# Moving one more value-chunk low-part split from VectorE to GpSimd in the cross-attention phase, with the loops around it re-spaced

A Trainium2 kernel in raw Bass, reviewed for correctness before it was run.

## The reference

~~~python
import numpy as np
import jax
import jax.numpy as jnp
def _softmax(x, axis=-1):
    return jax.nn.softmax(x, axis=axis)
def _gelu(x):
    return jax.nn.gelu(x, approximate=True)
def _silu(x):
    return jax.nn.silu(x)
def _sigmoid(x):
    return jax.nn.sigmoid(x)
def _layernorm(x, axis=-1, eps=1e-05):
    m = jnp.mean(x, axis=axis, keepdims=True)
    v = jnp.var(x, axis=axis, keepdims=True)
    return (x - m) / jnp.sqrt(v + eps)
def _scatter_add(tgt, idx, src, axis=0):
    return tgt.at[idx].add(src)
def _segment_sum(src, seg, n):
    return jax.ops.segment_sum(src, seg, n)
kernel_name = 'mk_perceiver_d1_seqx_r4_c975f2'
def setup_inputs(seed: int=0):
    np.random.seed(seed)
    _w = jnp.asarray
    def _rec_inputs():
        import jax
        import jax.numpy as jnp
        _rk = jax.random.key(seed)
        x = -0.0003929 + 0.9999 * jax.random.normal(jax.random.fold_in(_rk, 1), (1, 256, 256), jnp.float32)
        _lenS = 256 - jax.random.randint(jax.random.fold_in(_rk, 7), (1,), 0, max(1, 256 // 4) + 1, jnp.int32)
        _lenS2 = 4096 - jax.random.randint(jax.random.fold_in(_rk, 8), (1,), 0, max(1, 4096 // 4) + 1, jnp.int32)
        _ctx_1024P = jax.random.normal(jax.random.fold_in(_rk, 11), (1, 16, 256), jnp.float32)
        _ctx_1024c = jax.random.dirichlet(jax.random.fold_in(_rk, 511), 0.3 * jnp.ones((16,), jnp.float32), (1, 4096))
        _ctx_1024t = jnp.einsum('bsk,bkd->bsd', _ctx_1024c, _ctx_1024P)
        _ctx_1024t = _ctx_1024t * jax.lax.rsqrt(jnp.mean(jnp.square(_ctx_1024t)) + 1e-12) * 0.953939
        ctx_1024 = 2.81802e-05 + 1.00001 * (_ctx_1024t + 0.3 * jax.random.normal(jax.random.fold_in(_rk, 611), (1, 4096, 256), jnp.float32))
        return (x, ctx_1024)
    x, ctx_1024 = _rec_inputs()
    def _L0_xattn_setup():
        import jax, jax.numpy as jnp
        import numpy as np
        B, SQ, SV, D = (8, 512, 512, 256)
        key = jax.random.key(seed)
        kq, kv = jax.random.split(key)
        query = jax.random.normal(kq, (B, SQ, D), dtype=jnp.float32)
        value = jax.random.normal(kv, (B, SV, D), dtype=jnp.float32)
        return {'query': query, 'value': value}
    _L0_xattn_all = _L0_xattn_setup()
    _L0_xattn_in = {k: v for k, v in _L0_xattn_all.items() if k in ()}
    del _L0_xattn_all
    def _L0_attn_setup():
        import math
        import jax, jax.numpy as jnp
        import numpy as np
        N_EMBD = 256
        N_HEAD = 16
        HEAD_DIM = N_EMBD // N_HEAD
        def alibi_slopes(n_heads):
            start = 2.0 ** (-2.0 ** (-(math.log2(n_heads) - 3)))
            return np.array([start * start ** i for i in range(n_heads)], dtype=np.float32)
        key = jax.random.key(seed)
        k1, k2, k3 = jax.random.split(key, 3)
        B, T, C = (2, 512, N_EMBD)
        x = jax.random.normal(k1, (B, T, C), dtype=jnp.float32)
        w_attn = jax.random.normal(k2, (3 * C, C), dtype=jnp.float32) * (1.0 / math.sqrt(C))
        w_proj = jax.random.normal(k3, (C, C), dtype=jnp.float32) * (1.0 / math.sqrt(C))
        return {'x': x, 'w_attn': w_attn, 'w_proj': w_proj}
    _L0_attn_all = _L0_attn_setup()
    _L0_attn_in = {k: v for k, v in _L0_attn_all.items() if k in ('w_attn', 'w_proj')}
    del _L0_attn_all
    def _L0_ffn_setup():
        import jax, jax.numpy as jnp
        import numpy as np
        B, T, C, H, E = (4, 512, 256, 512, 8)
        CAPACITY_FACTOR = 1.0
        key = jax.random.key(seed)
        ks = jax.random.split(key, 5)
        scale = 0.02
        return {'x': jax.random.normal(ks[0], (B, T, C), dtype=jnp.float32), 'Wg': jax.random.normal(ks[1], (E, C), dtype=jnp.float32) * scale, 'W1': jax.random.normal(ks[2], (E, H, C), dtype=jnp.float32) * scale, 'W2': jax.random.normal(ks[3], (E, C, H), dtype=jnp.float32) * scale, 'W3': jax.random.normal(ks[4], (E, H, C), dtype=jnp.float32) * scale}
    _L0_ffn_all = _L0_ffn_setup()
    _L0_ffn_in = {k: v for k, v in _L0_ffn_all.items() if k in ('Wg', 'W1', 'W2', 'W3')}
    del _L0_ffn_all
    return {'x': x, 'ctx_1024': ctx_1024, 'L0_attn_w_attn': _L0_attn_in['w_attn'], 'L0_attn_w_proj': _L0_attn_in['w_proj'], 'L0_ffn_Wg': _L0_ffn_in['Wg'], 'L0_ffn_W1': _L0_ffn_in['W1'], 'L0_ffn_W2': _L0_ffn_in['W2'], 'L0_ffn_W3': _L0_ffn_in['W3']}
def reference(x, ctx_1024, L0_attn_w_attn, L0_attn_w_proj, L0_ffn_Wg, L0_ffn_W1, L0_ffn_W2, L0_ffn_W3):
    import jax
    import jax.numpy as jnp
    def _L0_xattn_ref(query, value):
        import jax, jax.numpy as jnp
        import numpy as np
        B, SQ, SV, D = (8, 512, 512, 256)
        scores = jnp.einsum('bqd,bkd->bqk', query, value)
        distribution = jax.nn.softmax(scores, axis=-1)
        attention = jnp.einsum('bqk,bkd->bqd', distribution, value)
        return attention
    def _L0_attn_ref(x, w_attn, w_proj):
        import math
        import jax, jax.numpy as jnp
        import numpy as np
        N_EMBD = 256
        N_HEAD = 16
        HEAD_DIM = N_EMBD // N_HEAD
        def alibi_slopes(n_heads):
            start = 2.0 ** (-2.0 ** (-(math.log2(n_heads) - 3)))
            return np.array([start * start ** i for i in range(n_heads)], dtype=np.float32)
        B, T, C = x.shape
        H, D = (N_HEAD, HEAD_DIM)
        qkv = x @ w_attn.T
        q, k, v = jnp.split(qkv, 3, axis=-1)
        q = q.reshape(B, T, H, D).transpose(0, 2, 1, 3)
        k = k.reshape(B, T, H, D).transpose(0, 2, 1, 3)
        v = v.reshape(B, T, H, D).transpose(0, 2, 1, 3)
        att = jnp.einsum('bhqd,bhkd->bhqk', q, k) * (1.0 / math.sqrt(D))
        pos = jnp.arange(T)
        rel = pos[None, :] - pos[:, None]
        slopes = jnp.asarray(alibi_slopes(H))[:, None, None]
        causal = rel <= 0
        bias = jnp.where(causal, slopes * rel, -jnp.inf)
        att = att + bias[None]
        att = jax.nn.softmax(att, axis=-1)
        y = jnp.einsum('bhqk,bhkd->bhqd', att, v)
        y = y.transpose(0, 2, 1, 3).reshape(B, T, C)
        return y @ w_proj.T
    def _L0_ffn_ref(x, Wg, W1, W2, W3):
        import jax, jax.numpy as jnp
        import numpy as np
        B, T, C, H, E = (4, 512, 256, 512, 8)
        CAPACITY_FACTOR = 1.0
        b, t, c = x.shape
        e = Wg.shape[0]
        n = b * t
        capacity = max(1, int(CAPACITY_FACTOR * n / e))
        x_flat = x.reshape(n, c)
        scores = (x_flat @ Wg.T).T
        top_vals, token_idx = jax.lax.top_k(scores, capacity)
        token_w = jax.nn.softmax(top_vals, axis=-1)
        xg = x_flat[token_idx]
        h = jax.nn.silu(jnp.einsum('eic,ehc->eih', xg, W1)) * jnp.einsum('eic,ehc->eih', xg, W3)
        y = jnp.einsum('eih,ech->eic', h, W2) * token_w[..., None]
        out = jnp.zeros_like(x_flat).at[token_idx.reshape(-1)].add(y.reshape(-1, c))
        return out.reshape(b, t, c)
    x = x + _L0_xattn_ref(_layernorm(x, axis=-1), ctx_1024)
    x = x + _L0_attn_ref(_layernorm(x, axis=-1), L0_attn_w_attn, L0_attn_w_proj)
    x = x + _L0_ffn_ref(_layernorm(x, axis=-1), L0_ffn_Wg, L0_ffn_W1, L0_ffn_W2, L0_ffn_W3)
    return x
_drawn_inputs = setup_inputs
def setup_inputs(seed=0):
    import zlib
    import numpy as np
    out = dict(_drawn_inputs(seed))
    spreads = {}
    factors = {'L0_ffn_Wg': 8.0, 'L0_ffn_W1': 8.0, 'L0_ffn_W2': 8.0, 'L0_ffn_W3': 8.0}
    for name, (base, spread) in spreads.items():
        noise = np.random.default_rng([zlib.crc32(name.encode()), seed]).standard_normal(out[name].shape)
        drawn = base * np.exp(spread * noise) if base else spread * noise
        out[name] = jnp.asarray(drawn.astype(out[name].dtype))
    for name, factor in factors.items():
        out[name] = (out[name] * factor).astype(out[name].dtype)
    return out
~~~

## The kernel before

This version passed the check below.

Parts that the change does not touch are left out, as marked.

~~~python
import math
from contextlib import ExitStack
import concourse.bass as bass
import concourse.mybir as mybir
FP32 = mybir.dt.float32
FP32R = mybir.dt.float32r
ALU = mybir.AluOpType
ACT = mybir.ActivationFunctionType
AX = mybir.AxisListType
P = 128
T, C, S = 256, 256, 4096
TB, KC = T // P, C // P
CH = 512
NCH = S // CH
NT = CH // P
NH, HD = 16, 16
NG = NH // 4
HPT = P // HD
NO = NH // HPT
E, H, CAP = 8, 512, 32
KH = H // P
EG = E // 4
EPS = 1e-5
MASKED = -1e30
TAKEN = -3e38
SLOPES = [2.0 ** (-0.5 * (h + 1)) for h in range(NH)]
WARM_BEFORE_NORM_0 = 9
WARM_BEFORE_NORM_2 = 8
WARM_PER_ROUND = 4
S_TILES = [(i, b) for i in range(NCH - 3) for b in range(TB)] + [(i, b) for b in range(TB) for i in range(NCH - 3, NCH)]
P_TILES = [(0, 0), (1, 0)] + [t for i in range(2, NCH) for t in ((i, 0), (i - 2, 1))] + [(NCH - 2, 1), (NCH - 1, 1)]
S_AT = {t: n for n, t in enumerate(S_TILES)}
P_AT = {t: n for n, t in enumerate(P_TILES)}
SB, PB, KB = 4, 3, 4
POOL_V_LO = 2
def units(n):
    g, kind = n // 3, n % 3
    return (g, 0, range(0, 4), P) if kind == 0 else (g, 1, range(2 * kind - 2, 2 * kind), 2 * P)
NU = 3 * NG
VECTOR_COPIES = (0, 3, 6, 8, 9)
def build(nc, x, ctx_t, ctx_v, w_qkv, w_proj, w_gate, w_up, w_down, out):
    es = ExitStack()
    with es:
        def sem(name):
            return es.enter_context(nc.semaphore(name))
        cursor = [(nc.sbuf_base + 63) // 64 * 64]
        def at(name, shape, offset, dtype=FP32):
            return nc.alloc_sbuf_tensor_at(name, shape, dtype, offset=offset)
        def region(size):
            first = cursor[0]
            cursor[0] += (size * 4 + 63) // 64 * 64
            return first
        def sb(name, shape, dtype=FP32):
            return at(name, shape, region(math.prod(shape[1:])), dtype)
        x_sb = sb("x_sb", [P, TB, C])
        wqkv_sb = sb("wqkv_sb", [P, KC, 3 * C])
        wproj_sb = sb("wproj_sb", [P, NO, C])
        wg_sb = sb("wg_sb", [P, KC, E])
        ident = sb("ident", [P, P])
        power = sb("power", [P, 1])
        headmask = sb("headmask", [P, HPT])
        slot_no = sb("slot_no", [P, CAP])
        ones_row = sb("ones_row", [E, T])
        stats = sb("stats", [P, TB, 6])
        meanvar = sb("meanvar", [P, TB, 2])
        vareps = sb("vareps", [P, TB])
        rstd = sb("rstd", [P, TB])
        xn = sb("xn", [P, TB, C])
        xnT = sb("xnT", [P, KC, T])
        chunkneg = sb("chunkneg", [P, TB, NCH])
        negmax = sb("negmax", [P, TB])
        rdenom = sb("rdenom", [P, TB])
        q_hi = sb("q_hi", [P, KC, T], FP32R)
        q_lo = sb("q_lo", [P, KC, T], FP32R)
        up_first = region(4 * 2 * KC * H)
        wup_lo = at("wup_lo", [P, 4, 2, KC, H], up_first)
        v_in = at("v_in", [P, NCH, NT, C], up_first)
        v_lo = at("v_lo", [P, NCH, NT, C], up_first, FP32R)
        up_last = region(4 * 2 * KC * H)
        wup_hi = at("wup_hi", [P, 4, 2, KC, H], up_last)
        scores_sb = at("scores_sb", [P, TB, NCH, CH], up_last)
        wup_of = [wup_lo, wup_hi]
        down = region(E * KH * C)
        wdn_sb = at("wdn_sb", [P, E, KH, C], down)
        k_in = at("k_in", [P, KB, KC, CH], down)
        k_lo = at("k_lo", [P, KB, KC, CH], down, FP32R)
        k_hi = at("k_hi", [P, KB, KC, CH], down + KB * KC * CH * 4, FP32R)
        split_probs = region(2 * PB * CH)
        p_hi = at("p_hi", [P, PB, NT, P], split_probs, FP32R)
        p_lo = at("p_lo", [P, PB, NT, P], split_probs + PB * CH * 4, FP32R)
        room = region(NCH * NT * (C + 2))
        v_hi = at("v_hi", [P, NCH, NT, C + 2], room, FP32R)
        over_v_first = room
        over_v = [over_v_first]
        def carve(name, shape, region_at):
            first = region_at[0]
            region_at[0] += (math.prod(shape[1:]) * 4 + 63) // 64 * 64
            return at(name, shape, first)
        kM = carve("kM", [P, NH, T], over_v)
        k_plain = carve("k_plain", [P, 2, T], over_v)
        q_T = carve("q_T", [P, 2, T], over_v)
        aprobs = carve("aprobs", [P, 3, 512], over_v)
        biased = carve("biased", [P, 3, 512], over_v)
        assert over_v[0] <= room + NCH * NT * (C + 2) * 4
        room = region(NH * 3 * P)
        bias = at("bias", [P, NH, 3 * P], room)
        over_bias = [room]
        over_bias_end = cursor[0]
        aprobsT = sb("aprobsT", [P, 2, 4, 3, P])
        y_T = sb("y_T", [P, NO, T])
        UW = 32 * NH // 2
        vpad = sb("vpad", [P, TB, 2 * (UW + HD)])
        v_slots = [vpad[:, b].rearrange("p (u n) -> p u n", u=2)[:, :, 0:UW].rearrange(
            "p u (m d) -> p u m d", d=32)[:, :, :, 0:HD] for b in range(TB)]
        nmax = sb("nmax", [P, NU, 4])
        asum = sb("asum", [P, NO, TB, 4, 2])
        rsum = sb("rsum", [P, NO, TB, HPT])
        rwide = sb("rwide", [P, TB, HPT, HD])
        r_T = at("r_T", [P, NO, T], split_probs + PB * CH * 4)
        over_v = [over_v_first]
        rel = sb("rel", [P, 3 * P])
        scores = carve("scores", [E, T], over_v)
        work = carve("work", [E, T], over_v)
        expd = carve("expd", [E, T], over_v)
        taken = carve("taken", [E, T], over_v)
        place = carve("place", [E, 2, T], over_v)
        top = sb("top", [E, CAP])
        negtop = sb("negtop", [E, 1])
        wsum = sb("wsum", [E, 1])
        pw = sb("pw", [P, TB * E])
        xn_hi, xn_lo = (q[:, :, :].rearrange("p k t -> p (k t)").rearrange("p (b c) -> p b c", b=TB)
                        for q in (q_hi, q_lo))
        onehot = p_hi[:, 0].rearrange("p n q -> p (n q)").rearrange("p (b n) -> p b n", b=TB)
        weighted = carve("weighted", [P, TB, E * CAP], over_bias)
        scatter = carve("scatter", [P, EG, TB, P], over_bias)
        xg_T = carve("xg_T", [P, KC, E * CAP], over_bias)
        act = carve("act", [P, EG, H], over_bias)
        h_T = carve("h_T", [P, EG, KH, P], over_bias)
        y_e = carve("y_e", [P, EG, C], over_bias)
        x_out = carve("x_out", [P, TB, C], over_bias)
        assert over_bias[0] <= over_bias_end
        assert cursor[0] <= 229368, cursor[0]
        banks = [es.enter_context(nc.psum_tensor(f"bank{i}", [P, 512], FP32)) for i in range(8)]
        s_bank, t_bank, o_bank = banks[0:4], [banks[4], banks[5], banks[0]], banks[6:8]
        ln_ps = [banks[2 + b][:, 0:C].rearrange("p (k t) -> p k t", k=KC) for b in range(TB)]
        k_ps, q_ps = ([banks[i][:, 0:C].rearrange("p (m t) -> p m t", m=2) for i in pair] for pair in ((1, 6), (0, 5)))
        v_ps = [banks[i][:, 0:C] for i in (4, 3)]
        as_bank = [banks[0], banks[1], banks[6]]
        at_bank = [banks[7], banks[2]]
        y_ps, r_ps = ([bank[:, at:at + P] for bank in banks[4:6]] for at in (0, P))
        proj_ps = [banks[3][:, 0:C], banks[0][:, 0:C]]
        router_ps = banks[0][0:E, 0:T]
        place_ps = [banks[1][:, 0:TB * E], banks[4][:, 0:TB * E]]
        xg_ps = [banks[3][:, 0:E * CAP], banks[2][:, 0:E * CAP]]
        scatter_ps = banks[0][:, :].rearrange("p (g b t) -> p g b t", g=EG, b=TB)
        up_ps = [[banks[4], banks[5]], [banks[6], banks[7]]]
        hT_ps = [banks[1], banks[0]]
        down_ps = [banks[2][:, 0:C], banks[3][:, 0:C]]
        moe_ps = [banks[4][:, 0:C], banks[5][:, 0:C]]
        x_loaded = sem("x_loaded")
        k_loaded = [sem(f"k_loaded{j}") for j in range(KB)]
        v_loaded = [sem(f"v_loaded{j}") for j in range(NCH)]
        wqkv_loaded = sem("wqkv_loaded")
        wproj_loaded = sem("wproj_loaded")
        wg_loaded = sem("wg_loaded")
        wup_loaded = [sem(f"wup_loaded{g}") for g in range(EG)]
        wdn_loaded = [sem(f"wdn_loaded{g}") for g in range(EG)]
        out_stored = sem("out_stored")
        const_step = sem("const_step")
        ident_ready = sem("ident_ready")
        power_ready = sem("power_ready")
        consts_ready = sem("consts_ready")
        dve_step = sem("dve_step")
        vareps_ready = sem("vareps_ready")
        rstd_ready = sem("rstd_ready")
        xn_ready = sem("xn_ready")
        xnT_in_psum = sem("xnT_in_psum")
        xnT_ready = sem("xnT_ready")
        q_hi_ready = sem("q_hi_ready")
        q_lo_ready = sem("q_lo_ready")
        k_hi_ready = sem("k_hi_ready")
        k_lo_ready = sem("k_lo_ready")
        v_ones_ready = sem("v_ones_ready")
        v_hi_ready = sem("v_hi_ready")
        v_lo_ready = sem("v_lo_ready")
        scores_in_psum = sem("scores_in_psum")
        scores_kept_s = sem("scores_kept_s")
        chunkmax_ready = sem("chunkmax_ready")
        negmax_ready = sem("negmax_ready")
        probs_ready = sem("probs_ready")
        probsT_in_psum = sem("probsT_in_psum")
        p_hi_ready = sem("p_hi_ready")
        p_lo_ready = sem("p_lo_ready")
        values_ready = sem("values_ready")
        qkv_in_psum = sem("qkv_in_psum")
        q_ready = sem("q_ready")
        k_plain_ready = sem("k_plain_ready")
        vpad_ready = sem("vpad_ready")
        rel_step = sem("rel_step")
        rel_ready = sem("rel_ready")
        bias_ready = sem("bias_ready")
        vzero_ready = sem("vzero_ready")
        kM_ready = [sem(f"kM_ready{g}") for g in range(NG)]
        rwide_ready = sem("rwide_ready")
        ascores_ready = sem("ascores_ready")
# ... lines 206 to 252 left out
            for i in range(KB, NCH):
                sync.wait_ge(scores_in_psum, S_AT[i - KB, 1] + 1)
                sync.dma_start(k_in[:, i % KB], ctx_t[i]).then_inc(k_loaded[i % KB], 16)
                sync.dma_start(v_in[:, i - KB], ctx_v[i - KB]).then_inc(v_loaded[i - KB], 16)
            for i in range(NCH - KB, NCH):
                sync.dma_start(v_in[:, i], ctx_v[i]).then_inc(v_loaded[i], 16)
            sync.dma_start(wqkv_sb[:, :, :], w_qkv).then_inc(wqkv_loaded, 16)
            sync.dma_start(wproj_sb[:, :, :], w_proj).then_inc(wproj_loaded, 16)
            sync.dma_start(wg_sb[:, :, :], w_gate).then_inc(wg_loaded, 16)
            sync.wait_ge(scores_in_psum, TB * NCH)
            for g in range(EG):
                sync.dma_start(wdn_sb[:, 4 * g:4 * g + 4], w_down[:, 4 * g:4 * g + 4]).then_inc(wdn_loaded[g], 16)
            sync.wait_ge(probsT_in_psum, TB * NCH)
            sync.dma_start(wup_hi[:, :, :, :, :], w_up[:, 4:8]).then_inc(wup_loaded[1], 16)
            sync.wait_ge(values_ready, TB * NCH)
            sync.dma_start(wup_lo[:, :, :, :, :], w_up[:, 0:4]).then_inc(wup_loaded[0], 16)
            for b in range(TB):
                sync.wait_ge(x_final, b + 1)
                sync.dma_start(out[:, b], x_out[:, b]).then_inc(out_stored, 16)
            sync.wait_ge(out_stored, 16 * TB)
        @block.gpsimd
        def _(pool):
            nc.gpsimd.memset(ident[:, :], 0.0).then_inc(const_step, 1)
            nc.gpsimd.memset(power[:, :], -0.5).then_inc(power_ready, 1)
            pool.wait_ge(const_step, 1)
            nc.gpsimd.affine_select(out=ident[:, :], in_=ident[:, :], compare_op=ALU.not_equal, fill=1.0, base=0,
                                    pattern=[[-1, P]], channel_multiplier=1).then_inc(ident_ready, 1)
            def rstd_of(n, b):
                pool.wait_ge(vareps_ready, TB * n + b + 1)
                nc.gpsimd.tensor_tensor(rstd[:, b:b + 1], vareps[:, b:b + 1], power[:, :],
                                        ALU.pow).then_inc(rstd_ready, 1)
            pool.wait_ge(power_ready, 1)
            for b in range(TB):
                rstd_of(0, b)
            nc.gpsimd.iota(rel[:, 0:2 * P], pattern=[[1, 2 * P]], base=-P, channel_multiplier=-1,
                           allow_small_or_imprecise_dtypes=True).then_inc(rel_step, 1)
            nc.gpsimd.iota(rel[:, 2 * P:], pattern=[[1, P]], base=0, channel_multiplier=-1,
                           allow_small_or_imprecise_dtypes=True).then_inc(rel_step, 1)
            pool.wait_ge(rel_step, 2)
            nc.gpsimd.affine_select(out=rel[:, 0:2 * P], in_=rel[:, 0:2 * P], compare_op=ALU.is_ge, fill=MASKED,
                                    base=P, pattern=[[-1, 2 * P]], channel_multiplier=1).then_inc(rel_ready, 1)
            nc.gpsimd.affine_select(out=rel[:, 2 * P:], in_=rel[:, 2 * P:], compare_op=ALU.is_ge, fill=MASKED,
                                    base=0, pattern=[[-1, P]], channel_multiplier=1).then_inc(rel_ready, 1)
            nc.gpsimd.memset(headmask[:, :], 1.0).then_inc(const_step, 1)
            nc.gpsimd.memset(ones_row[:, :], 1.0).then_inc(consts_ready, 1)
            nc.gpsimd.iota(slot_no[:, :], pattern=[[1, CAP]], base=1, channel_multiplier=0,
                           allow_small_or_imprecise_dtypes=True).then_inc(consts_ready, 1)
            pool.wait_ge(const_step, 2)
            nc.gpsimd.affine_select(out=headmask[:, :], in_=headmask[:, :], compare_op=ALU.is_ge, fill=0.0, base=0,
                                    pattern=[[-HD, HPT]], channel_multiplier=1).then_inc(const_step, 1)
            pool.wait_ge(const_step, 3)
            nc.gpsimd.affine_select(out=headmask[:, :], in_=headmask[:, :], compare_op=ALU.is_ge, fill=0.0,
                                    base=HD - 1, pattern=[[HD, HPT]],
                                    channel_multiplier=-1).then_inc(consts_ready, 1)
            nc.gpsimd.memset(vpad[:, :, :], 0.0).then_inc(vzero_ready, 1)
            nc.gpsimd.memset(v_hi[:, :, :, C:C + 1].bitcast(FP32), 1.0).then_inc(v_ones_ready, 1)
            nc.gpsimd.memset(v_hi[:, :, :, C + 1:C + 2].bitcast(FP32), 0.0).then_inc(v_ones_ready, 1)
            def bias_heads(first, end):
                for h in range(first, end):
                    nc.gpsimd.tensor_scalar(bias[:, h], rel[:, :], SLOPES[h], None, ALU.mult).then_inc(bias_ready, 1)
            def split_v_hi(i):
                pool.wait_ge(v_loaded[i], 16)
                nc.gpsimd.tensor_copy(v_hi[:, i, :, 0:C], v_in[:, i]).then_inc(v_hi_ready, 1)
            def split_v_lo(i):
                pool.wait_ge(v_hi_ready, i + 1)
                nc.gpsimd.tensor_tensor(v_lo[:, i], v_in[:, i], v_hi[:, i, :, 0:C].bitcast(FP32),
                                        ALU.subtract).then_inc(v_lo_ready, 1)
            pool.wait_ge(rel_ready, 2)
            bias_heads(0, 2)
            for i in range(POOL_V_LO):
                split_v_hi(i)
                split_v_lo(i)
            for i in range(POOL_V_LO, NCH):
                split_v_hi(i)
                bias_heads(2 * i - 2, 2 * i)
            bias_heads(2 * NCH - 2, NH)
            for b in range(TB):
                rstd_of(1, b)
            pool.wait_ge(consts_ready, 3)
            for g in (1, 3):
                for b in range(TB):
                    pool.wait_ge(k_plain_ready, b + 1)
                    cols = slice(b * P, (b + 1) * P)
                    for h in range(4 * g, 4 * g + 4):
                        nc.gpsimd.tensor_scalar(kM[:, h, cols], k_plain[:, h // HPT, cols],
                                                headmask[:, h % HPT:h % HPT + 1], None,
                                                ALU.mult).then_inc(kM_ready[g], 1)
            for b in range(TB):
                rstd_of(2, b)
            pool.wait_ge(xn_hi_ready, 1)
            nc.gpsimd.tensor_tensor(xn_lo, xn[:, :, :], xn_hi.bitcast(FP32), ALU.subtract).then_inc(xn_lo_ready, 1)
            pool.wait_ge(onehot_ready, TB)
            pool.wait_ge(pw_ready, 1)
            nc.gpsimd.tensor_tensor(weighted[:, :, :].rearrange("p b (e j) -> p (b e) j", j=CAP),
                                    onehot.rearrange("p b (e j) -> p (b e) j", j=CAP).bitcast(FP32),
                                    pw[:, :].unsqueeze(2).to_broadcast([P, TB * E, CAP]),
                                    ALU.mult).then_inc(weighted_ready, 1)
        @block.vector
        def _(dve):
            steps = [0]
            def step(ins):
                steps[0] += 1
                ins.then_inc(dve_step, 1)
                dve.wait_ge(dve_step, steps[0])
            def norm_stats(b):
                step(nc.vector.bn_stats(stats[:, b], x_sb[:, b]))
                step(nc.vector.bn_aggr(meanvar[:, b], stats[:, b]))
                nc.vector.tensor_scalar(vareps[:, b:b + 1], meanvar[:, b, 1:2], EPS, None,
                                        ALU.add).then_inc(vareps_ready, 1)
            def norm_apply(n, b):
                dve.wait_ge(rstd_ready, TB * n + b + 1)
                nc.vector.tensor_scalar(xn[:, b], x_sb[:, b], meanvar[:, b, 0:1], rstd[:, b:b + 1], ALU.subtract,
                                        ALU.mult).then_inc(xn_ready, 1)
            dve.wait_ge(x_loaded, 16)
            for b in range(TB):
                norm_stats(b)
            for b in range(TB):
                norm_apply(0, b)
            dve.wait_ge(k_hi_ready, 1)
            for k in range(KC):
                nc.vector.tensor_tensor(k_lo[:, 0, k], k_in[:, 0, k], k_hi[:, 0, k].bitcast(FP32),
                                        ALU.subtract).then_inc(k_lo_ready, 1)
                b = k
                dve.wait_ge(q_hi_ready, b + 1)
                cols = slice(b * P, (b + 1) * P)
                nc.vector.tensor_tensor(q_lo[:, :, cols], ln_ps[b], q_hi[:, :, cols].bitcast(FP32),
                                        ALU.subtract).then_inc(q_lo_ready, 1)
            def split_k_lo(i):
                dve.wait_ge(k_hi_ready, i + 1)
                nc.vector.tensor_tensor(k_lo[:, i % KB], k_in[:, i % KB], k_hi[:, i % KB].bitcast(FP32),
                                        ALU.subtract).then_inc(k_lo_ready, 2)
            def split_v_lo(i):
                dve.wait_ge(v_lo_ready, i)
                dve.wait_ge(v_hi_ready, i + 1)
                nc.vector.tensor_tensor(v_lo[:, i], v_in[:, i], v_hi[:, i, :, 0:C].bitcast(FP32),
                                        ALU.subtract).then_inc(v_lo_ready, 1)
            def chunk_max(i, b):
                n = S_AT[i, b]
                dve.wait_ge(scores_kept_s, n + 1)
                nc.vector.tensor_reduce(chunkneg[:, b, i:i + 1], scores_sb[:, b, i], AX.X, ALU.max,
                                        negate=True).then_inc(chunkmax_ready, 1)
            def row_max(b):
                dve.wait_ge(chunkmax_ready, S_AT[NCH - 1, b] + 1)
                nc.vector.tensor_reduce(negmax[:, b:b + 1], chunkneg[:, b], AX.X, ALU.min).then_inc(negmax_ready, 1)
            def lo_of(i, b):
                h = P_AT[i, b]
                dve.wait_ge(p_hi_ready, h + 1)
                nc.vector.tensor_tensor(p_lo[:, h % PB].rearrange("p n q -> p (n q)"), t_bank[h % PB][:, :],
                                        p_hi[:, h % PB].rearrange("p n q -> p (n q)").bitcast(FP32),
                                        ALU.subtract).then_inc(p_lo_ready, 1)
            def add_attention(b):
                dve.wait_ge(values_ready, P_AT[NCH - 1, b] + 1)
                step(nc.vector.reciprocal(rdenom[:, b:b + 1], o_bank[b][:, C:C + 1]))
                step(nc.vector.scalar_tensor_tensor(x_sb[:, b], o_bank[b][:, 0:C], rdenom[:, b:b + 1], x_sb[:, b],
                                                    ALU.mult, ALU.add))
            for i in range(NCH - 3):
                split_k_lo(i + 1)
                for b in range(TB):
                    chunk_max(i, b)
            for i in range(NCH - 3, NCH):
                if i < NCH - 1:
                    split_k_lo(i + 1)
                chunk_max(i, 0)
            row_max(0)
            chunk_max(NCH - 3, 1)
            lo_of(*P_TILES[0])
            chunk_max(NCH - 2, 1)
            chunk_max(NCH - 1, 1)
            row_max(1)
            lo_of(*P_TILES[1])
            for i in range(2, NCH):
                split_v_lo(i)
                for h in (2 * i - 2, 2 * i - 1):
                    lo_of(*P_TILES[h])
            lo_of(*P_TILES[TB * NCH - 2])
            add_attention(0)
            norm_stats(0)
            lo_of(*P_TILES[TB * NCH - 1])
            norm_apply(1, 0)
            add_attention(1)
            norm_stats(1)
            norm_apply(1, 1)
            dve.wait_ge(consts_ready, 3)
            def mask_k(g, b):
                dve.wait_ge(k_plain_ready, b + 1)
                cols = slice(b * P, (b + 1) * P)
                for h in range(4 * g, 4 * g + 4):
                    nc.vector.tensor_scalar(kM[:, h, cols], k_plain[:, h // HPT, cols],
                                            headmask[:, h % HPT:h % HPT + 1], None, ALU.mult).then_inc(kM_ready[g], 1)
            def bias_unit(n):
                g, b, heads, keys = units(n)
                dve.wait_ge(ascores_ready, n + 1)
                dve.wait_ge(bias_ready, 4 * (g + 1))
                if n >= 3:
                    dve.wait_ge(aprobs_ready, n - 2)
                for m, j in enumerate(heads):
                    at = (1 - b) * 2 * P
                    last = nc.vector.tensor_tensor_reduce(
                        out=biased[:, n % 3, m * keys:(m + 1) * keys], in0=as_bank[n % 3][:, m * keys:(m + 1) * keys],
                        in1=bias[:, 4 * g + j, at:at + keys], scale=-1.0, scalar=-MASKED, op0=ALU.add, op1=ALU.min,
                        accum_out=nmax[:, n, m:m + 1])
                last.then_inc(biased_ready, 1)
            def copy_transposed(n):
                dve.wait_ge(aprobsT_in_psum, n + 1)
                if n >= 6:
                    dve.wait_ge(y_in_psum, TB * (n // 3 - 2) + (1 if n % 3 == 0 else 2))
                nc.vector.tensor_copy(*transposed(n)).then_inc(aprobsT_ready[n % 3], 1)
            def spread_sums(o, b):
                dve.wait_ge(aprobs_ready, 6 * o + (4, 6)[b])
                step(nc.vector.reciprocal(rsum[:, o, b], asum[:, o, b].rearrange("p j u -> p (j u)")))
                if o:
                    dve.wait_ge(y_in_psum, TB * (2 * o - 1) + b + 1)
                nc.vector.tensor_copy(rwide[:, b], rsum[:, o, b].unsqueeze(2).to_broadcast(
                    [P, HPT, HD])).then_inc(rwide_ready, 1)
            def normalize_y(o, b):
                cols = slice(b * P, (b + 1) * P)
                dve.wait_ge(y_in_psum, TB * (2 * o + 1) + b + 1)
                step(nc.vector.tensor_copy(r_T[:, o, cols], r_ps[b]))
                nc.vector.tensor_tensor(y_T[:, o, cols], y_ps[b], r_T[:, o, cols], ALU.mult).then_inc(y_T_ready, 1)
            def add_projected(b):
                dve.wait_ge(proj_ready, b + 1)
                step(nc.vector.tensor_tensor(x_sb[:, b], proj_ps[b], x_sb[:, b], ALU.add))
                norm_stats(b)
            mask_k(0, 0)
            mask_k(0, 1)
            for n in range(NU):
                bias_unit(n)
                if n == 3:
                    for b in range(TB):
                        mask_k(2, b)
                if n - 2 in VECTOR_COPIES:
                    copy_transposed(n - 2)
                if n > 0 and n % 6 == 0:
                    for b in range(TB):
                        spread_sums(n // 6 - 1, b)
                if n > 6 and n % 6 == 2:
                    for b in range(TB):
                        normalize_y(n // 6 - 1, b)
            for b in range(TB):
                spread_sums(NO - 1, b)
            for b in range(TB):
                normalize_y(NO - 1, b)
            add_projected(0)
            add_projected(1)
            norm_apply(2, 0)
            norm_apply(2, 1)
            dve.wait_ge(router_in_psum, 1)
            for r in range(CAP // 8):
                best = top[:, 8 * r:8 * r + 8]
                left = router_ps if r == 0 else work[:, :]
                step(nc.vector.max(best, left))
                if r == 0:
                    nc.vector.tensor_scalar(negtop[:, :], top[:, 0:1], -1.0, None, ALU.mult)
                nc.vector.match_replace(out=work[:, :], in_to_replace=best, in_values=left,
                                        imm_value=TAKEN).then_inc(round_ready, 1)
                dve.wait_ge(round_ready, r + 1)
                if r == 0:
                    nc.vector.tensor_copy(scores[:, :], router_ps).then_inc(scores_kept, 1)
            step(nc.vector.tensor_scalar(taken[:, :], work[:, :], TAKEN / 2, None, ALU.is_le))
            step(nc.vector.tensor_tensor_scan(place[:, 0], ones_row[:, :], taken[:, :], 0.0, ALU.mult, ALU.add))
            nc.vector.tensor_tensor(place[:, 0], place[:, 0], taken[:, :], ALU.mult).then_inc(place_ready, 1)
            dve.wait_ge(expd_ready, 1)
            nc.vector.tensor_tensor_reduce(out=expd[:, :], in0=expd[:, :], in1=taken[:, :], scale=1.0, scalar=0.0,
                                           op0=ALU.mult, op1=ALU.add, accum_out=wsum[:, :]).then_inc(wsum_ready, 1)
            dve.wait_ge(place_in_psum, 1)
            for b in range(TB):
                nc.vector.tensor_tensor(onehot[:, b].rearrange("p (e j) -> p e j", j=CAP),
                                        place_ps[0][:, b * E:(b + 1) * E].unsqueeze(2).to_broadcast([P, E, CAP]),
                                        slot_no[:, :].unsqueeze(1).to_broadcast([P, E, CAP]),
                                        ALU.is_equal).then_inc(onehot_ready, 1)
            dve.wait_ge(wsum_ready, 1)
            step(nc.vector.reciprocal(wsum[:, :], wsum[:, :]))
            nc.vector.tensor_scalar(place[:, 1], expd[:, :], wsum[:, :], None, ALU.mult).then_inc(weight_ready, 1)
            dve.wait_ge(place_in_psum, 2)
            nc.vector.tensor_copy(pw[:, :], place_ps[1]).then_inc(pw_ready, 1)
            dve.wait_ge(xg_in_psum, 2)
            nc.vector.tensor_copy(xg_T[:, 1], xg_ps[1]).then_inc(xg1_ready, 1)
            for g in range(EG):
                dve.wait_ge(silu_ready, g + 1)
                dve.wait_ge(up_in_psum, g + 1)
                nc.vector.tensor_tensor(act[:, g], up_ps[g][1][:, :], act[:, g], ALU.mult).then_inc(act_ready, 1)
            for g in range(EG):
                dve.wait_ge(down_in_psum, g + 1)
                nc.vector.tensor_copy(y_e[:, g], down_ps[g]).then_inc(y_e_ready, 1)
            for b in range(TB):
                dve.wait_ge(moe_in_psum, b + 1)
                nc.vector.tensor_tensor(x_out[:, b], moe_ps[b], x_sb[:, b], ALU.add).then_inc(x_final, 1)
        @block.scalar
        def _(scalar):
            def norm_T(n, b):
                scalar.wait_ge(xnT_in_psum, TB * n + b + 1)
                nc.scalar.activation(xnT[:, :, b * P:(b + 1) * P], ln_ps[b], ACT.Copy).then_inc(xnT_ready, 1)
            def split_k_hi(i):
                scalar.wait_ge(k_loaded[i % KB], 16 * (i // KB + 1))
                nc.scalar.activation(k_hi[:, i % KB], k_in[:, i % KB], ACT.Copy).then_inc(k_hi_ready, 1)
            def keep_scores(i, b):
                n = S_AT[i, b]
                scalar.wait_ge(scores_in_psum, n + 1)
                nc.scalar.activation(scores_sb[:, b, i], s_bank[n % SB][:, :], ACT.Copy).then_inc(scores_kept_s, 1)
            def exps(i, b):
                scalar.wait_ge(negmax_ready, b + 1)
                scalar.wait_ge(scores_kept_s, S_AT[i, b] + 1)
                nc.scalar.activation(scores_sb[:, b, i], scores_sb[:, b, i], ACT.Exp,
                                     bias=negmax[:, b:b + 1]).then_inc(probs_ready, 1)
            def hi_of(i, b):
                h = P_AT[i, b]
                scalar.wait_ge(probsT_in_psum, h + 1)
                nc.scalar.activation(p_hi[:, h % PB].rearrange("p n q -> p (n q)"), t_bank[h % PB][:, :],
                                     ACT.Copy).then_inc(p_hi_ready, 1)
            split_k_hi(0)
            for b in range(TB):
                scalar.wait_ge(xnT_in_psum, b + 1)
                nc.scalar.activation(q_hi[:, :, b * P:(b + 1) * P], ln_ps[b], ACT.Copy).then_inc(q_hi_ready, 1)
            split_k_hi(1)
            for i in range(NCH - 3):
                keep_scores(i, 0)
                split_k_hi(i + 2)
                keep_scores(i, 1)
            keep_scores(NCH - 3, 0)
            split_k_hi(NCH - 1)
            keep_scores(NCH - 2, 0)
            keep_scores(NCH - 1, 0)
            exps(*P_TILES[0])
            keep_scores(NCH - 3, 1)
            exps(*P_TILES[1])
            hi_of(*P_TILES[0])
            keep_scores(NCH - 2, 1)
            keep_scores(NCH - 1, 1)
            hi_of(*P_TILES[1])
            exps(*P_TILES[2])
            exps(*P_TILES[3])
            for h in range(2, TB * NCH):
                hi_of(*P_TILES[h])
                if h + 2 < TB * NCH:
                    exps(*P_TILES[h + 2])
            norm_T(1, 0)
            def copy_v(b):
                scalar.wait_ge(qkv_in_psum, 3 * b + 3)
                nc.scalar.activation(v_slots[b], v_ps[b].rearrange("p (u m d) -> p u m d", u=2, d=HD),
                                     ACT.Copy).then_inc(vpad_ready, 1)
            scalar.wait_ge(vzero_ready, 1)
            for b in range(TB):
                cols = slice(b * P, (b + 1) * P)
                scalar.wait_ge(qkv_in_psum, 3 * b + 1)
                nc.scalar.activation(k_plain[:, :, cols], k_ps[b], ACT.Copy).then_inc(k_plain_ready, 1)
# ... lines 598 to 649 left out
        def _(pe):
# ... lines 651 to 701 left out
            for i, b in S_TILES[:-1]:
                scores_of(i, b)
            transpose_of(*P_TILES[0])
            scores_of(*S_TILES[-1])
            transpose_of(*P_TILES[1])
            pe.wait_ge(v_ones_ready, 2)
            for h in range(TB * NCH):
                values_of(*P_TILES[h])
                if h == 0:
                    pe.wait_ge(scores_kept_s, S_AT[NCH - 1, 0] + 1)
                if h < 2:
                    transpose_of(*P_TILES[h + 2])
                if h == 2:
                    transpose_of(*P_TILES[4])
                if 2 <= h and h + 3 < TB * NCH:
                    transpose_of(*P_TILES[h + 3])
                if h == TB * NCH - 2:
                    norm_T(1, 0)
# ... lines 720 to 883 left out
def kernel(x, ctx_1024, L0_attn_w_attn, L0_attn_w_proj, L0_ffn_Wg, L0_ffn_W1, L0_ffn_W2, L0_ffn_W3):
# ... lines 885 to 907 left out
    aps = [nc.dram_tensor(k, a.shape, mybir.dt.from_np(a.dtype), kind="ExternalInput").ap()
           for k, a in arrays.items()]
    aps.append(nc.dram_tensor("x_out_dram", (P, TB, C), FP32, kind="ExternalOutput").ap())
# ... lines 911 to 914 left out
~~~

## The change

The low halves of the value chunks (`v_lo`) are split between GpSimd and VectorE. This version raises `POOL_V_LO` from 2 to 3, so GpSimd makes `v_lo` for chunks 0 to 2 and VectorE starts at chunk 3. The VectorE loop is re-indexed so that each remaining `split_v_lo(i)` sits between the `lo_of` calls of the probability tiles that come before it and the tile that first needs it. The aim is to take work off VectorE at the start of the values phase.

~~~diff
--- before.py
+++ after.py
@@ -31,9 +31,9 @@
 P_TILES = [(0, 0), (1, 0)] + [t for i in range(2, NCH) for t in ((i, 0), (i - 2, 1))] + [(NCH - 2, 1), (NCH - 1, 1)]
 S_AT = {t: n for n, t in enumerate(S_TILES)}
 P_AT = {t: n for n, t in enumerate(P_TILES)}
 SB, PB, KB = 4, 3, 4
-POOL_V_LO = 2
+POOL_V_LO = 3
 def units(n):
     g, kind = n // 3, n % 3
     return (g, 0, range(0, 4), P) if kind == 0 else (g, 1, range(2 * kind - 2, 2 * kind), 2 * P)
 NU = 3 * NG
@@ -419,12 +419,14 @@
             chunk_max(NCH - 2, 1)
             chunk_max(NCH - 1, 1)
             row_max(1)
             lo_of(*P_TILES[1])
-            for i in range(2, NCH):
+            lo_of(*P_TILES[2])
+            for i in range(POOL_V_LO, NCH):
                 split_v_lo(i)
-                for h in (2 * i - 2, 2 * i - 1):
+                for h in (2 * i - 3, 2 * i - 2):
                     lo_of(*P_TILES[h])
+            lo_of(*P_TILES[TB * NCH - 3])
             lo_of(*P_TILES[TB * NCH - 2])
             add_attention(0)
             norm_stats(0)
             lo_of(*P_TILES[TB * NCH - 1])
~~~

## The check

The check is the build for the chip, then a run in the instruction-level simulator with its race detector on. The run must end, and the outputs must be finite and agree with the reference within bounds. The ways it can end:

A. it passes
B. a data race: two accesses to the same memory (SBUF, PSUM or DRAM) that nothing orders, a PSUM bank conflict among them
C. a semaphore race: a wait that different increments can meet, or an increment or clear that is not ordered with a wait and can change what the wait sees
D. deadlock or hang: instructions wait on each other for ever, whether the build finds the cycle, the simulator stops, or the run times out
E. NaN or inf turns up in an output or on the way
F. wrong values: finite, but they differ from the reference by more than the check allows
G. a read of memory that was never written or still holds another tile's data, or an access out of bounds
H. the build refuses the kernel: no space, an operand or instruction that the hardware rules do not allow, or a check of the builder such as low-precision accumulation
I. the chip stops the program with an error

## The review, before the run

**`v_lo` hand-over.** GpSimd now runs `split_v_hi(i); split_v_lo(i)` for i = 0, 1, 2, and VectorE runs `split_v_lo(i)` for i = 3..7. That gives 3 + 5 = 8 increments of `v_lo_ready`, as before. VectorE's `dve.wait_ge(v_lo_ready, i)` at i = 3 needs exactly GpSimd's three, so the increments stay in chunk order. GpSimd's low split waits `v_hi_ready >= i + 1`. The Trainium skill's GPSIMD Engine Reference asks for a semaphore wait when one Q7 core reads partitions another core wrote; here this wait orders each low split after the `v_hi` copy that it reads. The in-place write of `v_lo` over `v_in` stays within one chunk. Safe.

**`lo_of` coverage.** The calls are h = 0, 1, 2, then (3, 4), (5, 6), (7, 8), (9, 10), (11, 12) for i = 3..7, then 13, 14 and 15. Each of the 16 tiles appears once and in order, so `p_lo_ready` keeps its meaning. Tile (i, 0) is h = 2i − 2, and `split_v_lo(i)` comes before it. No new cycle: the three GpSimd splits depend only on `v_loaded` and their own high parts. Safe.

**`v_hi_ready`.** 3 + 5 = 8 increments, in order. Safe.

**Bias heads.** This deserves the least trust. `POOL_V_LO` also bounds the GpSimd loop that builds the ALiBi bias:

`for i in range(POOL_V_LO, NCH): split_v_hi(i); bias_heads(2 * i - 2, 2 * i)`

- Before: `bias_heads(0, 2)`, then i = 2..7 gives heads 2..13, then `bias_heads(2 * NCH - 2, NH)` gives 14 and 15. All 16 heads are built.
- After: heads 0 and 1, then i = 3..7 gives heads 4..13, then 14 and 15. That is 14 heads. The loop starts at (4, 6), so **heads 2 and 3 are never built**. The fixed `bias_heads(0, 2)` and the `2 * i - 2` formula were matched to `POOL_V_LO = 2`.

No other code in the GpSimd block calls `bias_heads`. `bias` has its own region. The tensors carved over it (`weighted`, `scatter`, `xg_T` and others) belong to the later expert phase, so nothing fills those bytes beforehand.

**First consumer.** `bias_unit(0)` has g = 0, b = 0 and heads 0..3. Its `dve.wait_ge(bias_ready, 4 * (g + 1))` needs 4. Heads 0, 1, 4 and 5 supply those four increments, so the wait passes although it no longer means "heads 0..3 are ready".

At m = 2 the `tensor_tensor_reduce` reads `bias[:, 2, 256:384]`, which was never written and which the simulator holds as NaN. The add makes `biased[:, 0, 256:384]` NaN. Head 3 does the same at m = 3. The exponentials would carry it on.

**Later consequence.** `bias_ready` ends at 14. Units of g = 1 and g = 2 wait for 8 and 12 and find their own heads written. Units 9..11 (g = 3) wait for 16, which never comes. VectorE would stop at `bias_unit(9)` and the kernel would hang. This follows the NaN by nine units, so it shows first only if non-finite values are not checked as instructions execute. The code's finite sentinels (`MASKED = -1e30`, `TAKEN = -3e38`) fit a run that checks finiteness on the way.

**Races.** `bias_ready` is incremented only by GpSimd, in order. Every head that does get written is written before the wait that covers it. No PSUM bank assignment or buffer rotation changes.

**Build.** Shapes, dtypes and addresses are unchanged, so nothing new can be refused.

Chances: A 1%, B 1%, C 1%, D 33%, E 43%, F 1%, G 19%, H 1%, I 0%.

Forecast: E.

## The result

The version read memory that it had not written, or went out of bounds.

~~~text
RuntimeError: Attempt to read data for sbuf tensor bias_86 (id: 43) accessed memory that's uninitialized
~~~

## The repair

A later version passed the same check. Against the failing version:

~~~diff
--- before.py
+++ after.py
@@ -312,19 +312,19 @@
                     nc.gpsimd.tensor_scalar(bias[:, h], rel[:, :], SLOPES[h], None, ALU.mult).then_inc(bias_ready, 1)
             def split_v_hi(i):
                 pool.wait_ge(v_loaded[i], 16)
                 nc.gpsimd.tensor_copy(v_hi[:, i, :, 0:C], v_in[:, i]).then_inc(v_hi_ready, 1)
             def split_v_lo(i):
                 pool.wait_ge(v_hi_ready, i + 1)
                 nc.gpsimd.tensor_tensor(v_lo[:, i], v_in[:, i], v_hi[:, i, :, 0:C].bitcast(FP32),
                                         ALU.subtract).then_inc(v_lo_ready, 1)
             pool.wait_ge(rel_ready, 2)
-            bias_heads(0, 2)
+            bias_heads(0, 2 * POOL_V_LO - 2)
             for i in range(POOL_V_LO):
                 split_v_hi(i)
                 split_v_lo(i)
             for i in range(POOL_V_LO, NCH):
                 split_v_hi(i)
                 bias_heads(2 * i - 2, 2 * i)
             bias_heads(2 * NCH - 2, NH)
             for b in range(TB):
                 rstd_of(1, b)
~~~

## Why

**The fault.** `POOL_V_LO` does two jobs in the GpSimd block. It sets how many chunks get their `v_lo` from GpSimd, and it is the lower bound of the loop that builds most of the ALiBi bias:

`for i in range(POOL_V_LO, NCH):` with `bias_heads(2 * i - 2, 2 * i)`

The earlier line `bias_heads(0, 2)` matches what the loop skips at its start only when the loop starts at i = 2, where `2 * i - 2` is 2. The change set `POOL_V_LO = 3` and left both lines alone.

| | `bias_heads(0, 2)` | loop | `bias_heads(2 * NCH - 2, NH)` | heads built |
|---|---|---|---|---|
| before | 0, 1 | 2..13 | 14, 15 | 16 |
| after | 0, 1 | 4..13 | 14, 15 | 14 |

Heads 2 and 3 have no writer in the code shown. `bias` takes its own `region(NH * 3 * P)`. The tensors carved over it serve the later expert phase.

**How the message comes about.** The first reader in VectorE's code order is `bias_unit(0)`, with g = 0, b = 0, heads 0..3 and 128 keys. Its wait, `dve.wait_ge(bias_ready, 4 * (g + 1))`, needs 4. The semaphore counts heads and does not name them, so heads 0, 1, 4 and 5 satisfy it. With `at = (1 - b) * 2 * P` = 256, the pass m = 2 reads `bias[:, 2, 256:384]`. Nothing has written that range. The simulator stops on the read itself: "Attempt to read data for sbuf tensor bias_86 (id: 43) accessed memory that's uninitialized". No NaN has to reach a result first.

**A second consequence, not run.** On the lines shown, `bias_ready` ends at 14. `bias_unit(9)`, the first unit with g = 3, waits for 16 and would never be released. It comes later in VectorE's program order than the refused read.

**The repair.** Its one changed line is `bias_heads(0, 2 * POOL_V_LO - 2)`. With `POOL_V_LO` = 3 it builds heads 0..3. The loop goes on with 4..13 and the last call adds 14 and 15. The end of the prefix now equals the loop's first `2 * i - 2` by construction.

This is a cure. The missing data is written, `bias_ready` reaches 16 again, and a wait for 4 once more means heads 0..3. The repaired version passed the check.

**Not involved.** The repair keeps `POOL_V_LO = 3` and the whole re-spaced VectorE loop: `lo_of(*P_TILES[2])`, the `(2 * i - 3, 2 * i - 2)` pairs, and the added `lo_of(*P_TILES[TB * NCH - 3])`. That version passed, so neither the move of one low split to GpSimd nor the re-spacing caused this failure.

**Not settled.** The message names the tensor but no instruction, head or offset. That `bias_unit(0)` at m = 2 is the refused read comes from the code, as does the later hang.

## On a chip

Yes, by the code: nothing in the code shown computes the slices for heads 2 and 3, so their scores would get whatever those bytes held. VectorE would then wait at `bias_unit(9)` for 16 on a semaphore that ends at 14, an unsatisfiable wait of the kind the Trainium skill's Debugging Trainium Hangs lists as a cause of kernel hangs. Not run on a chip.

## The review in hindsight

The review named the cause: heads 2 and 3 are never built, and the first read is `bias[:, 2, 256:384]` in `bias_unit(0)`, let through by a wait of 4 met by heads 0, 1, 4 and 5. It then chose E, and the result is G.

The step that went wrong is "The add makes `biased[:, 0, 256:384]` NaN". It assumed, without checking, that the read would be carried out and the fault would show downstream as a value. Its own words already described case G, a read of memory that was never written. That event comes before any NaN the add could produce, and the check lists it as an ending of its own, so G belonged ahead of E.

The support offered, the finite sentinels `MASKED` and `TAKEN`, says nothing about unwritten reads. The 33% for D was also too high: `bias_unit(9)` follows the bad read in the same VectorE program, as the review itself said.

## What to carry to other kernels

When a constant changes, find every line that uses it and every literal that was matched to its old value. Here a prefix of 2 and a loop starting at `2 * POOL_V_LO - 2` covered each head exactly once only for the old number. List the indices a split range writes after the change and compare them with what the readers need, because a counting semaphore can be satisfied by other items than the ones wanted. When a VectorE operand in SBUF covers bytes never written, as `bias` does here, expect the simulator to stop at that read, before NaN or a later hang can show.
